# A change to a kernel

A Trainium2 kernel in raw Bass. Each change is traced through the code before it is run; then its result is given, and at the end why.

## The kernel

This version passes the check below. Parts that the changes do not touch are left out, as marked.

~~~python
import numpy as np
import concourse.bass as bass
from concourse import mybir
from concourse.alu_op_type import AluOpType as ALU
ACT = mybir.ActivationFunctionType
F32 = mybir.dt.float32
U32 = mybir.dt.uint32
I32 = mybir.dt.int32
F32R = mybir.dt.float32r
AX = mybir.AxisListType
P = 128
LN_EPS = 1e-5
MASKED = -3.0e38
class SbufMap:
    def __init__(self, nc):
        self.nc = nc
        self.at = -(-nc.sbuf_base // 32) * 32
    def region(self, nbytes):
        start, self.at = self.at, self.at + -(-nbytes // 32) * 32
        assert self.at <= self.nc.sbuf_usable_end, self.at
        return start
    def tensor(self, name, shape, dtype=F32):
        return self.inside([self.region(4 * int(np.prod(shape[1:]))), None], name, shape, dtype)
    def inside(self, cursor, name, shape, dtype=F32):
        nbytes = -(-4 * int(np.prod(shape[1:])) // 32) * 32
        t = self.nc.alloc_sbuf_tensor_at(name, shape, dtype, offset=cursor[0])
        cursor[0] += nbytes
        assert cursor[1] is None or cursor[0] <= cursor[1], name
        return t
def build(nc, x, ctxT, wqT, wkvT, woT, gateT, guT, dnT, sguT, sdnT, out):
    NB, SQ, H = x.shape
    L = ctxT.shape[0]
    C = H // P
    HD = 32
    NH = H // HD
    R = P // HD
    E = guT.shape[0]
    F = dnT.shape[1]
    FS = sdnT.shape[0]
    T = NB * SQ
    TOPK = 2
    NT = (TOPK * T + E * (P - 1)) // P
    FK = [(k, min(P, F - k)) for k in range(0, F, P)]
    FSK = [(k, min(P, FS - k)) for k in range(0, FS, P)]
    NQ = 4
    TQ = T // NQ
    BQ = NB // NQ
    SCALE = float(np.float32(1.0) / np.sqrt(np.float32(HD)))
    assert L == P and NT == 21 and NB == 8 and R == 4 and TQ == BQ * SQ
    m = SbufMap(nc)
    GU, DN = C * 2 * F, len(FK) * H
    w_exp_at = m.region(4 * E * (GU + DN))
    w_gu = nc.alloc_sbuf_tensor_at("w_gu", [P, E * GU], F32, offset=w_exp_at)
    w_dn = nc.alloc_sbuf_tensor_at("w_dn", [P, E * DN], F32, offset=w_exp_at + 4 * E * GU)
    w_shared_at = m.region(4 * (C * 2 * FS + len(FSK) * H))
# ... lines 56 to 62 left out
    ident = m.tensor("ident", [P, P])
    w_gate = m.tensor("w_gate", [P, C, E])
    small = [m.at, nc.sbuf_usable_end]
    BLK = 4
    NBLK = NB // BLK
    W = BLK * SQ
    att = [w_exp_at, w_shared_at]
    def loaded_and_split(name, shape):
        at = att[0]
        raw = m.inside(att, name, shape)
        lo = nc.alloc_sbuf_tensor_at(name + "_lo", shape, F32R, offset=at)
        return raw, (m.inside(att, name + "_hi", shape, F32R), lo)
    w_q, w_q2 = loaded_and_split("w_q", [P, C, H])
    w_kv, w_kv2 = loaded_and_split("w_kv", [P, 2 * H])
    w_o, w_o2 = loaded_and_split("w_o", [P, C, H])
    ctx, ctx2 = loaded_and_split("ctx", [P, NB, SQ])
    mask = m.inside(att, "mask", [SQ, C, SQ])
    xn = [m.inside(att, f"xn{i}", [SQ, H]) for i in range(2)]
    xnT = (m.inside(att, "xnT_hi", [P, C, W], F32R), m.inside(att, "xnT_lo", [P, C, W], F32R))
    qT = [m.inside(att, f"qT{i}", [P, C, W]) for i in range(NBLK)]
    kT = [m.inside(att, f"kT{i}", [P, C, W]) for i in range(NBLK)]
    v_sb = m.inside(att, "v_sb", [SQ, H])
    score = [m.inside(att2, f"score{r}", [SQ, C, SQ]) for r in range(R)]
    prob = [m.inside(att, f"prob{r}", [SQ, C, SQ]) for r in range(R)]
    probT = [m.inside(att, f"probT{r}", [SQ, C, SQ]) for r in range(R)]
    oT = (m.inside(att2, "oT_hi", [P, C, SQ], F32R), m.inside(att2, "oT_lo", [P, C, SQ], F32R))
    keep = [att[0], w_shared_at]
    keep_from = keep[0]
    x2n = m.inside(keep, "x2n", [SQ, H])
    x2n_all = m.inside(keep, "x2n_all", [SQ, NB, H])
    loop = [x2nT_at, x2nT_at + 4 * C * T]
    xsT = m.inside(loop, "xsT", [P, C, P])
    silu_e = m.inside(loop, "silu_e", [P, F])
    act_e = m.inside(loop, "act_e", [P, F])
    actT_e = m.inside(loop, "actT_e", [P, len(FK), P])
    y_sb = m.inside(loop, "y_sb", [P, H])
    gath = [w_shared_at, m.at]
    y_tok = m.inside(gath, "y_tok", [SQ, NB, TOPK, H])
    sb = lambda name, shape, dtype=F32: m.inside(small, name, shape, dtype)
    silu_s = [sb(f"silu_s{i}", [P, TQ]) for i in range(2)]
    actT_s = sb("actT_s", [P, len(FSK), TQ])
    xs_in = sb("xs_in", [P, H])
    zeros = xs_in
    negmax = sb("negmax", [SQ, R, C])
    rowsum = sb("rowsum", [SQ, R, C])
    rrow = sb("rrow", [SQ, R, C])
    bn1, mv1, var1, rstd1 = (sb(n, [SQ, NB, k]) for n, k in (("bn1", 6), ("mv1", 2), ("var1", 1), ("rstd1", 1)))
    bn2, mv2, var2, rstd2 = (sb(n, [SQ, NB, k]) for n, k in (("bn2", 6), ("mv2", 2), ("var2", 1), ("rstd2", 1)))
    minus_half = sb("minus_half", [SQ, 1])
    sb = lambda name, shape, dtype=F32: m.inside(keep, name, shape, dtype)
    tri = sb("tri", [SQ, SQ])
    ones = sb("ones", [SQ, P])
    down8 = sb("down8", [SQ, NB, E])
    below = sb("below", [P, E, E])
    thresh = sb("thresh", [P, E, T // P])
    tile_no = sb("tile_no", [1, NT, E])
    rt = lambda name: sb(name, [SQ, NB, E])
    logit, pexp, prb, eq, cand, oh1, oh2, prb2 = (rt(n) for n in "logit pexp prb eq cand oh1 oh2 prb2".split())
    rv = lambda name: sb(name, [SQ, NB])
    lmax, lsum, lrec, first1, first2 = (rv(n) for n in "lmax lsum lrec first1 first2".split())
    topw = m.inside(small, "topw", [SQ, TOPK, NB])
    picked = sb("picked", [SQ, NB + 1, E])
    before = sb("before", [SQ, NB + 1, E])
# ... lines 126 to 132 left out
    slot2 = rt("slot2")
    slot_i = m.inside(small, "slot_i", [SQ, TOPK, NB], U32)
    started = sb("started", [1, NT, E])
    eid_f = sb("eid_f", [1, NT])
    eid = m.inside(small, "eid", [1, NT], I32)
    bank = [nc.alloc_psum_tensor(f"bank{i}", [P, 512], F32) for i in range(8)]
    S = bank[0:4]
    A, B, CC, D = bank[4:8]
    xs_dram = nc.dram_tensor("xs_dram", [NT * P, H], F32, kind="Internal")
    ys_dram = nc.dram_tensor("ys_dram", [NT * P, H], F32, kind="Internal")
    names = (
        "x0 xrest wq wkv wo wgate ctx sgu sdnw we "
        "const zt sel zero "
        "ctx_hi ctx_lo wkv_hi wkv_lo wq_hi wq_lo wo_hi wo_lo "
        "bs1 st1 rs1a rs1b xn T1 xnT_hi xnT_lo Q QT K KT V Vs "
        "S ms mask exp rr prob PT probT O oT_hi oT_lo "
        "op x1 bs2 st2 rs2a rs2b x2n cp T2 x2T "
        "lg rt rtc lexp trip rank pos scat "
        "sg ssil sact sdn sres "
        "xin Tx xsT eg esil eact Ta aT edn ey yst fin out").split()
    s = {n: nc.alloc_semaphore(f"s_{n}") for n in names}
    s_gat = [nc.alloc_semaphore(f"s_gat{b}") for b in range(NB)]
    def chunked(b, n=H):
        return b[0:SQ, 0:n]
    def wait_alone(eng, sem, value):
        eng.wait_ge(sem, value)
        eng.nop(nofuse=True)
    with nc.Block() as block:
        @block.sync
        def _(sp):
            sp.dma_start(ctx[:, :, :], ctxT[:, :, 0:SQ]).then_inc(s["ctx"], 16)
            sp.dma_start(xres[:, 0, :], x[0]).then_inc(s["x0"], 16)
            sp.dma_start(w_kv[:, :], wkvT).then_inc(s["wkv"], 16)
            sp.dma_start(xres[:, 1:NB, :], x[1:NB].rearrange("b q d -> q b d")).then_inc(s["xrest"], 16)
            sp.dma_start(w_q[:, :, :], wqT.rearrange("(c p) d -> p c d", p=P)).then_inc(s["wq"], 16)
            sp.dma_start(w_o[:, :, :], woT.rearrange("(c p) d -> p c d", p=P)).then_inc(s["wo"], 16)
            sp.dma_start(w_gate[:, :, :], gateT).then_inc(s["wgate"], 16)
            sp.wait_ge(s["zt"], 1)
            sp.dma_start(xs_dram[:, :].rearrange("(n p) d -> p n d", p=P),
                         zeros[:, :].unsqueeze(1).to_broadcast([P, NT, H])).then_inc(s["zero"], 16)
            sp.dma_start(w_sgu[:, :, :], sguT).then_inc(s["sgu"], 16)
            def load_gu(e, sem):
                sp.dma_start(w_gu[:, e * GU:(e + 1) * GU], guT[e].rearrange("p c f -> p (c f)")).then_inc(sem, 16)
            def load_dn(e, sem):
                k2 = F // P * P
                at = w_dn[:, e * DN:(e + 1) * DN].rearrange("p (k d) -> p k d", d=H)
                sp.dma_start(at[:, 0:k2 // P, :],
                             dnT[e, 0:k2, :].rearrange("(k p) d -> p k d", p=P)).then_inc(sem, 16)
                sp.dma_start(at[0:F - k2, k2 // P, :], dnT[e, k2:F, :]).then_inc(sem, 16)
            n_early = sum(w_exp_at + 4 * (E * GU + (e + 1) * DN) <= keep_from for e in range(E))
            sp.wait_ge(s["op"], NB)
            whole = FS // P * P
            sp.dma_start(w_sdn[:, 0:whole // P, :],
                         sdnT[0:whole, :].rearrange("(k p) d -> p k d", p=P)).then_inc(s["sdnw"], 16)
            sp.dma_start(w_sdn[0:FS - whole, whole // P, :], sdnT[whole:FS, :]).then_inc(s["sdnw"], 16)
            for e in range(E):
                load_gu(e, s["we"])
            for e in range(n_early):
                load_dn(e, s["we"])
            sp.wait_ge(s["pos"], 3)
            sp.wait_ge(s["scat"], 16 * TOPK * NB)
            for e in range(n_early, E):
                load_dn(e, s["we"])
            def load_x(i):
                sp.dma_start(xs_in[:, :], xs_dram[bass.ds(i * P, P), :]).then_inc(s["xin"], 16)
            def store_y(i):
                sp.dma_start(ys_dram[bass.ds(i * P, P), :], y_sb[:, :]).then_inc(s["yst"], 16)
            load_x(0)
            sp.wait_ge(s["Tx"], 1)
            load_x(1)
            with sp.Fori(1, NT - 1) as i:
                sp.wait_ge(s["Tx"], i + 1)
                load_x(i + 1)
                sp.wait_ge(s["ey"], i)
                store_y(i - 1)
            for i in (NT - 2, NT - 1):
                sp.wait_ge(s["ey"], i + 1)
                store_y(i)
            for b in range(NB):
                sp.wait_ge(s["fin"], b + 1)
                sp.dma_start(out[b], xres[:, b, :]).then_inc(s["out"], 16)
            sp.wait_ge(s["out"], 16 * NB)
        @block.gpsimd
        def _(pool):
            cnt = [0]
            def own(ins):
                cnt[0] += 1
                ins.then_inc(s["sel"], 1)
                pool.wait_ge(s["sel"], cnt[0])
            own(pool.memset(ident[:, :], 0.0))
            pool.affine_select(out=ident[:, :], in_=ident[:, :], compare_op=ALU.not_equal, fill=1.0, base=0,
                               pattern=[[-1, P]], channel_multiplier=1).then_inc(s["const"], 1)
            pool.memset(minus_half[:, :], -0.5).then_inc(s["const"], 1)
            pool.memset(zeros[:, :], 0.0).then_inc(s["zt"], 1)
            own(pool.memset(mask[:, :, :], 0.0))
            pool.affine_select(out=mask[:, :, :], in_=mask[:, :, :], compare_op=ALU.is_ge, fill=MASKED, base=0,
                               pattern=[[0, C], [-1, SQ]], channel_multiplier=1).then_inc(s["const"], 1)
            pool.wait_ge(s["const"], 3)
            def rstd(n, stats, var, rs, mv, own_sem, done):
                pool.wait_ge(s[stats], n + 1)
                pool.tensor_scalar(var[:, n, :], mv[:, n, 1:2], LN_EPS, 1.0, ALU.add, ALU.mult).then_inc(s[own_sem], 1)
                pool.wait_ge(s[own_sem], n + 1)
                pool.tensor_tensor(rs[:, n, :], var[:, n, :], minus_half[:, :], ALU.pow).then_inc(s[done], 1)
            for n in range(NB):
                rstd(n, "st1", var1, rstd1, mv1, "rs1a", "rs1b")
            pool.wait_ge(s["wo"], 16)
            pool.tensor_copy(w_o2[0][:, :, :], w_o[:, :, :]).then_inc(s["wo_hi"], 1)
            pool.wait_ge(s["wo_hi"], 1)
            pool.tensor_tensor(w_o2[1][:, :, :], w_o[:, :, :], w_o2[0][:, :, :].bitcast(F32), ALU.subtract)\
                .then_inc(s["wo_lo"], 1)
            own(pool.memset(tri[:, :], 1.0))
            own(pool.affine_select(out=tri[:, :], in_=tri[:, :], compare_op=ALU.is_gt, fill=0.0, base=0,
                                   pattern=[[1, SQ]], channel_multiplier=-1))
            own(pool.memset(ones[:, :], 1.0))
            own(pool.iota(down8[:, :, :], [[0, NB], [-1, E]], base=E, channel_multiplier=0,
                          allow_small_or_imprecise_dtypes=True))
            own(pool.memset(below[:, :, :], 1.0))
            own(pool.affine_select(out=below[:, :, :], in_=below[:, :, :], compare_op=ALU.is_gt, fill=0.0, base=0,
                                   pattern=[[1, E], [-1, E]], channel_multiplier=0))
            own(pool.iota(thresh[:, :, :], [[0, E], [P, T // P]], base=0, channel_multiplier=0,
                          allow_small_or_imprecise_dtypes=True))
            own(pool.iota(tile_no[:, :, :], [[1, NT], [0, E]], base=0, channel_multiplier=0,
                          allow_small_or_imprecise_dtypes=True))
            pool.memset(before[:, 0:1, :], 0.0).then_inc(s["const"], 1)
            for n in range(NB):
                rstd(n, "st2", var2, rstd2, mv2, "rs2a", "rs2b")
                pool.wait_ge(s["x2n"], n + 1)
                pool.tensor_copy(x2n_all[:, n, :], x2n[:, :]).then_inc(s["cp"], 1)
            pool.wait_ge(s["zero"], 16)
            pool.wait_ge(s["cp"], NB)
            pool.wait_ge(s["pos"], 2)
            for b in range(NB):
                for k in range(TOPK):
                    pool.indirect_dma_start(
                        out=xs_dram[:, :], out_offset=bass.IndirectOffsetOnAxis(ap=slot_i[:, k, b:b + 1], axis=0),
                        in_=x2n_all[:, b, :], in_offset=None).then_inc(s["scat"], 16)
            pool.wait_ge(s["yst"], 16 * NT)
            for b in range(NB):
                for k in range(TOPK):
                    pool.indirect_dma_start(
                        out=y_tok[:, b, k, :], out_offset=None, in_=ys_dram[:, :],
                        in_offset=bass.IndirectOffsetOnAxis(ap=slot_i[:, k, b:b + 1], axis=0)).then_inc(s_gat[b], 16)
        @block.tensor
        def _(pe):
            def transposes(dst, src):
                for c in range(C):
                    ins = pe.transpose(dst[:, c * SQ:(c + 1) * SQ], src[:, c * P:(c + 1) * P], ident[0:SQ, 0:SQ])
                return ins
            def product(dst, terms, start=True, stop=True):
                passes = [(a[i], b[j]) for a, b in terms for i, j in ((1, 0), (0, 1), (0, 0))]
                for n, (a, b) in enumerate(passes):
                    ins = pe.matmul(dst, a, b, start=start and n == 0, stop=stop and n == len(passes) - 1)
                return ins
            def both(pair, *at):
                return tuple(t[at] for t in pair)
            every = slice(None)
            def t1(n, bank_):
                pe.wait_ge(s["xn"], n + 1)
                transposes(bank_, xn[n % 2]).then_inc(s["T1"], 1)
            def q_proj(k, j, bank_):
                product(bank_[:, 0:W], [(both(w_q2, every, c, slice(j * P, (j + 1) * P)), both(xnT, every, c, every))
                                        for c in range(C)]).then_inc(s["Q"], 1)
            def k_proj(k, j, bank_):
                product(bank_[:, 0:W], [(both(w_kv2, every, slice(j * P, (j + 1) * P)),
                                         both(ctx2, every, slice(k * BLK, (k + 1) * BLK), every))]).then_inc(s["K"], 1)
            def v_proj(n):
                product(A[0:SQ, :], [(both(ctx2, every, n, every), both(w_kv2, every, slice(H, 2 * H)))])\
                    .then_inc(s["V"], 1)
            def out_proj(n, first, last):
                pe.wait_ge(s["oT_hi"], n + 1)
                pe.wait_ge(s["oT_lo"], n + 1)
                ins = product(D[0:SQ, :], [(both(oT, every, c, every), both(w_o2, every, c, every))
                                           for c in range(first, last)], first == 0, last == C)
                if last == C:
                    ins.then_inc(s["op"], 1)
            def t2(n):
                pe.wait_ge(s["x2n"], n + 1)
                transposes(B, x2n).then_inc(s["T2"], 1)
            def scores(b):
                k, cols = b // BLK, slice(b % BLK * SQ, (b % BLK + 1) * SQ)
                pe.wait_ge(s["QT"], C * (k + 1))
                pe.wait_ge(s["KT"], C * (k + 1))
                for c in range(C):
                    for r in range(R):
                        rows = slice(HD * r, HD * (r + 1))
                        ins = pe.matmul(S[r][0:SQ, c * SQ:(c + 1) * SQ], qT[k][rows, c, cols], kT[k][rows, c, cols],
                                        start=True, stop=True)
                        if c == C - 1:
                            ins.then_inc(s["S"], 1)
# ... lines 322 to 335 left out
                pe.wait_ge(s["QT"], n - BLK + 1)
                t1(n, bank[n])
            pe.wait_ge(s["xnT_hi"], BLK + 1)
            pe.wait_ge(s["xnT_lo"], BLK + 1)
            v_proj(0)
            pe.wait_ge(s["xnT_hi"], NB)
            pe.wait_ge(s["xnT_lo"], NB)
            def fill(j):
                q_proj(1, j, D)
                k_proj(1, j, CC)
            fill(0)
            for b in range(NB):
                if b >= 2:
                    t2(b - 2)
                if b + 1 < NB:
                    pe.wait_ge(s["mask"], R * (b + 1))
                    scores(b + 1)
                if 1 <= b + 1 < C:
                    pe.wait_ge(s["QT"], C + b + 1)
                    if b >= 2:
                        pe.wait_ge(s["x1"], b - 1)
                    pe.wait_ge(s["KT"], C + b + 1)
                    if b >= 1:
                        pe.wait_ge(s["oT_hi"], b)
                        pe.wait_ge(s["oT_lo"], b)
                    fill(b + 1)
                for r in range(R):
                    pe.wait_ge(s["prob"], R * b + r + 1)
                    if r == 0:
                        pe.wait_ge(s["Vs"], b + 1)
                    if r == 1 and b >= 2:
                        pe.wait_ge(s["x2T"], b - 1)
                    if r >= 2:
                        pe.wait_ge(s["probT"], R * b + r - 1)
                    for c in range(C):
                        ins = pe.transpose((A, B)[r % 2][0:SQ, c * SQ:(c + 1) * SQ], prob[r][:, c, :],
                                           ident[0:SQ, 0:SQ])
                    ins.then_inc(s["PT"], 1)
                    if b >= 1 and r == 1:
                        pe.wait_ge(s["QT"], C * NBLK if b >= C - 1 else C + b + 2)
                        if b >= 2:
                            pe.wait_ge(s["x1"], b - 1)
# ... lines 378 to 381 left out
                    if b >= 1 and r == 3:
                        out_proj(b - 1, C // 2, C)
                pe.wait_ge(s["KT"], C * NBLK if b >= C - 1 else C + b + 2)
                for h in range(NH):
                    r, c = h % R, h // R
# ... lines 387 to 396 left out
            def shared_block(q):
                for j, (k, w) in enumerate(FSK):
                    n = len(FSK) * q + j
                    G, U = S[j % 2], S[2 + j % 2]
                    if j >= 2:
                        wait_alone(pe, s["sact"], n - 1)
                    for dst, f0 in ((G, k), (U, FS + k)):
                        for c in range(C):
                            ins = pe.matmul(dst[0:w, 0:TQ], w_sgu[:, c, f0:f0 + w], x2nT[:, c, bass.ds(q * TQ, TQ)],
                                            start=c == 0, stop=c == C - 1)
                    ins.then_inc(s["sg"], 1)
                pe.wait_ge(s["sdnw"], 32)
                for t in range(BQ):
                    dst = (A, D)[t]
                    for j, (k, w) in enumerate(FSK):
                        if t == 0:
                            pe.wait_ge(s["sact"], len(FSK) * q + j + 1)
                        ins = pe.matmul(dst[0:SQ, :], actT_s[0:w, j, t * SQ:(t + 1) * SQ], w_sdn[0:w, j, :],
                                        start=j == 0, stop=j == len(FSK) - 1)
                    ins.then_inc(s["sdn"], 1)
            pe.wait_ge(s["sgu"], 16)
            pe.wait_ge(s["mask"], R * NB)
            pe.wait_ge(s["x2T"], NB - 1)
            pe.wait_ge(s["x1"], NB)
            t2(NB - 1)
            shared_block(0)
            pe.wait_ge(s["x2T"], NB)
# ... lines 424 to 427 left out
                                    start=c == 0, stop=c == C - 1)
            ins.then_inc(s["lg"], 1)
            pe.wait_ge(s["sres"], BQ)
            shared_block(1)
            pe.wait_ge(s["trip"], 1)
            pe.matmul(B[0:SQ, 0:NB * E], tri[:, :], picked[:, 0:NB, :], start=True, stop=False)
            pe.matmul(B[0:SQ, 0:NB * E], ones[:, 0:SQ], before[:, 0:NB, :], start=False, stop=True).then_inc(s["rank"], 1)
            pe.matmul(CC[:, 0:E], ones[:, :], before[:, NB, :], start=True, stop=True).then_inc(s["rank"], 1)
            with pe.Fori(2, NQ) as q:
                pe.wait_ge(s["sres"], BQ * q)
                shared_block(q)
            def gate_up(i):
                pe.wait_ge(s["xsT"], i + 1)
                e = pe.value_load(eid[0:1, bass.ds(i, 1)], min_val=0, max_val=E - 1)
                for dst, f0 in ((S[0], 0), (S[1], F)):
                    for c in range(C):
                        ins = pe.matmul(dst[:, 0:F], xsT[:, c, :], w_gu[:, bass.ds(e * GU + (c * 2 * F + f0), F)],
                                        start=c == 0, stop=c == C - 1)
                    ins.then_inc(s["eg"], 1)
            def t_x(i):
                pe.wait_ge(s["xin"], 16 * i + 16)
                for c in range(C):
                    ins = pe.transpose(S[2][:, c * P:(c + 1) * P], xs_in[:, c * P:(c + 1) * P], ident[:, :])
                ins.then_inc(s["Tx"], 1)
            def down(i):
                pe.wait_ge(s["aT"], i + 1)
                e = pe.value_load(eid[0:1, bass.ds(i, 1)], min_val=0, max_val=E - 1)
                for j, (k, w) in enumerate(FK):
                    ins = pe.matmul(A[:, :], actT_e[0:w, j, :], w_dn[0:w, bass.ds(e * DN + j * H, H)],
                                    start=j == 0, stop=j == len(FK) - 1)
                ins.then_inc(s["edn"], 1)
            def t_act(i):
                pe.wait_ge(s["eact"], i + 1)
                for j, (k, w) in enumerate(FK):
                    ins = pe.transpose(S[3][0:w, j * P:(j + 1) * P], act_e[:, k:k + w], ident[:, :])
                ins.then_inc(s["Ta"], 1)
            pe.wait_ge(s["sres"], NB)
            t_x(0)
            pe.wait_ge(s["pos"], 3)
            pe.wait_ge(s["we"], 16 * 3 * E)
            gate_up(0)
            t_x(1)
            t_act(0)
            gate_up(1)
            t_x(2)
            down(0)
            t_act(1)
            with pe.Fori(2, NT - 1) as i:
                gate_up(i)
                t_x(i + 1)
                pe.wait_ge(s["ey"], i - 1)
                down(i - 1)
                t_act(i)
            gate_up(NT - 1)
            pe.wait_ge(s["ey"], NT - 2)
            down(NT - 2)
            t_act(NT - 1)
            pe.wait_ge(s["ey"], NT - 1)
            down(NT - 1)
        @block.scalar
        def _(act):
            def copy_out(dst, src, sem):
                act.activation(dst, src, ACT.Copy).then_inc(s[sem], 1)
            def as_chunks(b, w=SQ, p=P):
                return b[0:p, 0:C * w].rearrange("p (c q) -> p c q", c=C)
            def hi(dst, src, sem):
                copy_out(dst, src, sem)
            def put_xnT(n, bank_):
                act.wait_ge(s["T1"], n + 1)
                at = n % BLK * SQ
                hi(xnT[0][:, :, at:at + SQ], as_chunks(bank_), "xnT_hi")
            def put_qT(k, j, bank_):
                act.wait_ge(s["Q"], C * k + j + 1)
                copy_out(qT[k][:, j, :], bank_[:, 0:W], "QT")
            def put_kT(k, j, bank_):
                act.wait_ge(s["K"], C * k + j + 1)
                copy_out(kT[k][:, j, :], bank_[:, 0:W], "KT")
            def put_v(n):
                act.wait_ge(s["V"], n + 1)
                copy_out(v_sb[:, :], A[0:SQ, :], "Vs")
            def put_x2T(n):
                act.wait_ge(s["T2"], n + 1)
                copy_out(x2nT[:, :, n * SQ:(n + 1) * SQ], as_chunks(B), "x2T")
            def exps(b, r):
                act.wait_ge(s["mask"], R * b + r + 1)
                if b >= 1:
                    act.wait_ge(s["PT"], R * (b - 1) + r + 1)
                for c in range(C):
                    ins = act.activation(prob[r][:, c, :], score[r][:, c, :], ACT.Exp, bias=negmax[:, r, c:c + 1],
                                         accum_out=rowsum[:, r, c:c + 1])
                ins.then_inc(s["exp"], 1)
            def put_pT(b, r):
                act.wait_ge(s["PT"], R * b + r + 1)
                copy_out(probT[r][:, :, :], as_chunks((A, B)[r % 2], p=SQ), "probT")
            act.wait_ge(s["ctx"], 16)
            hi(ctx2[0][:, :, :], ctx[:, :, :], "ctx_hi")
            act.wait_ge(s["wkv"], 16)
            hi(w_kv2[0][:, :], w_kv[:, :], "wkv_hi")
            for j in range(C):
                put_kT(0, j, bank[4 + j])
            act.wait_ge(s["wq"], 16)
            hi(w_q2[0][:, :, :], w_q[:, :, :], "wq_hi")
            for n in range(BLK):
# ... lines 531 to 539 left out
            for b in range(NB):
# ... lines 541 to 545 left out
                for r in range(0, R, 2):
                    put_pT(b, r)
                    put_pT(b, r + 1)
                    if b + 1 < NB:
                        exps(b + 1, r // 2)
                act.wait_ge(s["O"], b + 1)
                hi(oT[0][:, :, :], as_chunks(CC), "oT_hi")
                if b + 1 < NB:
                    put_v(b + 1)
                    exps(b + 1, 2)
                    exps(b + 1, 3)
            def shared_silu(q):
                for j, (k, w) in enumerate(FSK):
                    act.wait_ge(s["sg"], len(FSK) * q + j + 1)
                    act.activation(silu_s[j % 2][0:w, :], S[j % 2][0:w, 0:TQ], ACT.Silu).then_inc(s["ssil"], 1)
            put_x2T(NB - 2)
            put_x2T(NB - 1)
            shared_silu(0)
            act.wait_ge(s["rt"], 1)
            act.activation(pexp[:, :, :], logit[:, :, :], ACT.Exp).then_inc(s["lexp"], 1)
            shared_silu(1)
            with act.Fori(2, NQ) as q:
                shared_silu(q)
            def put_xsT(i):
                act.wait_ge(s["Tx"], i + 1)
                copy_out(xsT[:, :, :], as_chunks(S[2], w=P), "xsT")
            def silu(i):
                act.wait_ge(s["eg"], 2 * i + 1)
                act.activation(silu_e[:, :], S[0][:, 0:F], ACT.Silu).then_inc(s["esil"], 1)
            def put_y(i, wait=True):
                act.wait_ge(s["edn"], i + 1)
                if wait:
                    act.wait_ge(s["yst"], 16 * i)
                copy_out(y_sb[:, :], A[:, :], "ey")
            act.wait_ge(s["sdn"], NB)
            put_xsT(0)
            silu(0)
            put_xsT(1)
            silu(1)
            put_xsT(2)
            put_y(0, wait=False)
            with act.Fori(2, NT - 1) as i:
                silu(i)
                put_xsT(i + 1)
                put_y(i - 1)
            silu(NT - 1)
            put_y(NT - 2)
            put_y(NT - 1)
        @block.vector
        def _(dve):
            def stats(n, bn, mv, own_sem, done):
                dve.bn_stats(bn[:, n, :], xres[:, n, :]).then_inc(s[own_sem], 1)
                dve.wait_ge(s[own_sem], n + 1)
                dve.bn_aggr(mv[:, n, :], bn[:, n, :]).then_inc(s[done], 1)
            def apply(n, dst, mv, rs, ready, done):
                dve.wait_ge(s[ready], n + 1)
                dve.tensor_scalar(dst[:, :], xres[:, n, :], mv[:, n, 0:1], rs[:, n, :],
                                  ALU.subtract, ALU.mult).then_inc(s[done], 1)
            def lo(parts, src, hi_sem, value, sem, at):
                dve.wait_ge(s[hi_sem], value)
                hi_, lo_ = (t[at] for t in parts)
                dve.tensor_tensor(lo_, src, hi_.bitcast(F32), ALU.subtract).then_inc(s[sem], 1)
            def as_chunks(b):
                return b[:, 0:C * SQ].rearrange("p (c q) -> p c q", c=C)
            def stats1(n):
                stats(n, bn1, mv1, "bs1", "st1")
            def apply1(n):
                if n >= 2:
                    dve.wait_ge(s["T1"], n - 1)
                apply(n, xn[n % 2], mv1, rstd1, "rs1b", "xn")
            def xnT_lo(n, bank_):
                at = n % BLK * SQ
                lo(xnT, as_chunks(bank_), "xnT_hi", n + 1, "xnT_lo", (slice(None), slice(None), slice(at, at + SQ)))
            def add_attention(n):
                dve.wait_ge(s["op"], n + 1)
                dve.tensor_tensor(xres[:, n, :], xres[:, n, :], D[0:SQ, :], ALU.add).then_inc(s["x1"], 1)
                dve.wait_ge(s["x1"], n + 1)
                stats(n, bn2, mv2, "bs2", "st2")
            def apply2(n):
                if n >= 1:
                    dve.wait_ge(s["cp"], n)
                    dve.wait_ge(s["T2"], n)
                apply(n, x2n, mv2, rstd2, "rs2b", "x2n")
            def masked(b, r):
                dve.wait_ge(s["S"], R * b + r + 1)
                dve.scalar_tensor_tensor(out=score[r][:, :, :].rearrange("p c k -> p (c k)"),
                                         in0=S[r][0:SQ, 0:C * SQ], scalar=SCALE,
                                         in1=mask[:, :, :].rearrange("p c k -> p (c k)"),
                                         op0=ALU.mult, op1=ALU.add).then_inc(s["ms"], 1)
                dve.wait_ge(s["ms"], R * b + r + 1)
                dve.tensor_reduce(negmax[:, r, :], score[r][:, :, :], AX.X, ALU.max, negate=True)\
                   .then_inc(s["mask"], 1)
            def normalised(b, r):
                dve.wait_ge(s["exp"], R * b + r + 1)
                dve.reciprocal(rrow[:, r, :], rowsum[:, r, :]).then_inc(s["rr"], 1)
                dve.wait_ge(s["rr"], R * b + r + 1)
                dve.tensor_tensor(prob[r][:, :, :], prob[r][:, :, :],
                                  rrow[:, r, :].unsqueeze(2).to_broadcast([SQ, C, SQ]), ALU.mult)\
                   .then_inc(s["prob"], 1)
# ... lines 645 to 679 left out
                xnT_lo(n, bank[n])
            for r in range(R):
                normalised(0, r)
            for b in range(NB):
                if b + 1 < NB:
                    for r in range(R):
                        masked(b + 1, r)
                if b >= 1:
                    add_attention(b - 1)
                if b + 1 < NB:
                    normalised(b + 1, 0)
                    normalised(b + 1, 1)
                lo(oT, as_chunks(CC), "oT_hi", b + 1, "oT_lo", (whole, whole, whole))
                if b >= 1:
                    apply2(b - 1)
                if b + 1 < NB:
                    normalised(b + 1, 2)
                    normalised(b + 1, 3)
            add_attention(NB - 1)
            apply2(NB - 1)
            def shared_act(q):
                for j, (k, w) in enumerate(FSK):
                    dve.wait_ge(s["ssil"], len(FSK) * q + j + 1)
                    dve.tensor_tensor(actT_s[0:w, j, :], S[2 + j % 2][0:w, 0:TQ], silu_s[j % 2][0:w, :], ALU.mult)\
                       .then_inc(s["sact"], 1)
                for t in range(BQ):
                    dve.wait_ge(s["sdn"], BQ * q + t + 1)
                    at = xres[:, bass.ds(q * BQ + t, 1), :].rearrange("q b d -> q (b d)")
                    dve.tensor_tensor(at, at, (A, D)[t][0:SQ, :], ALU.add).then_inc(s["sres"], 1)
            cnt = [0]
            def link(ins):
                cnt[0] += 1
                ins.then_inc(s["rtc"], 1)
                dve.wait_ge(s["rtc"], cnt[0])
            def over_e(v):
                return v.unsqueeze(2).to_broadcast([SQ, NB, E])
            def pick(p, top, first, oh):
                link(dve.tensor_reduce(top, p[:, :, :], AX.X, ALU.max))
                link(dve.tensor_tensor(eq[:, :, :], p[:, :, :], over_e(top), ALU.is_equal))
                link(dve.tensor_tensor(cand[:, :, :], eq[:, :, :], down8[:, :, :], ALU.mult))
                link(dve.tensor_reduce(first[:, :], cand[:, :, :], AX.X, ALU.max))
                link(dve.tensor_tensor(oh[:, :, :], down8[:, :, :], over_e(first[:, :]), ALU.is_equal))
# ... lines 722 to 725 left out
            link(dve.tensor_reduce(lmax[:, :], lg, AX.X, ALU.max))
            dve.tensor_tensor(logit[:, :, :], lg, over_e(lmax[:, :]), ALU.subtract).then_inc(s["rt"], 1)
            dve.wait_ge(s["lexp"], 1)
            link(dve.tensor_reduce(lsum[:, :], pexp[:, :, :], AX.X, ALU.add))
# ... lines 730 to 742 left out
            dve.wait_ge(s["rank"], 2)
            link(dve.tensor_copy(count[:, :], CC[:, 0:E]))
            link(dve.tensor_tensor(overs[:, :, :], count[:, :].unsqueeze(2).to_broadcast([P, E, T // P]),
                                   thresh[:, :, :], ALU.is_gt))
            link(dve.tensor_reduce(tiles[:, :], overs[:, :, :], AX.X, ALU.add))
            link(dve.tensor_tensor(tilesb[:, :, :], tiles[:, :].unsqueeze(1).to_broadcast([P, E, E]),
                                   below[:, :, :], ALU.mult))
            link(dve.tensor_reduce(base[:, :], tilesb[:, :, :], AX.X, ALU.add))
            link(dve.scalar_tensor_tensor(out=slot[:, :, :], in0=base[0:SQ, :].unsqueeze(1).to_broadcast([SQ, NB, E]),
                                          scalar=float(P), in1=B[0:SQ, 0:NB * E].rearrange("p (b e) -> p b e", e=E),
                                          op0=ALU.mult, op1=ALU.add))
            link(dve.tensor_tensor(slot1[:, :, :], slot[:, :, :], oh1[:, :, :], ALU.mult))
            link(dve.tensor_tensor(slot2[:, :, :], slot[:, :, :], oh2[:, :, :], ALU.mult))
            with nc.allow_low_precision(reason="slots are whole numbers under 2^24, exact in both types"):
                dve.tensor_reduce(slot_i[:, 0, :], slot1[:, :, :], AX.X, ALU.add).then_inc(s["pos"], 1)
                dve.tensor_reduce(slot_i[:, 1, :], slot2[:, :, :], AX.X, ALU.add).then_inc(s["pos"], 1)
            link(dve.tensor_tensor(started[:, :, :], tile_no[:, :, :], base[0:1, :].unsqueeze(1).to_broadcast([1, NT, E]),
                                   ALU.is_ge))
            link(dve.tensor_reduce(eid_f[:, :], started[:, :, :], AX.X, ALU.add))
            dve.tensor_scalar(eid[:, :], eid_f[:, :], -1.0, None, ALU.add).then_inc(s["pos"], 1)
            with dve.Fori(2, NQ) as q:
                shared_act(q)
            def expert_act(i):
                dve.wait_ge(s["esil"], i + 1)
                dve.wait_ge(s["eg"], 2 * i + 2)
                dve.tensor_tensor(act_e[:, :], S[1][:, 0:F], silu_e[:, :], ALU.mult).then_inc(s["eact"], 1)
                dve.wait_ge(s["Ta"], i + 1)
                whole, rest = F // P, F % P
                dve.tensor_copy(actT_e[:, 0:whole, :], S[3][:, 0:whole * P].rearrange("p (k t) -> p k t", k=whole))
                dve.tensor_copy(actT_e[0:rest, whole, :], S[3][0:rest, whole * P:(whole + 1) * P]).then_inc(s["aT"], 1)
            expert_act(0)
            with dve.Fori(1, NT) as i:
                expert_act(i)
            for b in range(NB):
                dve.wait_ge(s_gat[b], 16 * TOPK)
                link(dve.scalar_tensor_tensor(out=xres[:, b, :], in0=y_tok[:, b, 0, :], scalar=topw[:, 0, b:b + 1],
                                              in1=xres[:, b, :], op0=ALU.mult, op1=ALU.add))
                dve.scalar_tensor_tensor(out=xres[:, b, :], in0=y_tok[:, b, 1, :], scalar=topw[:, 1, b:b + 1],
                                         in1=xres[:, b, :], op0=ALU.mult, op1=ALU.add).then_inc(s["fin"], 1)
def kernel(x, ctx_512, L0_xattn_Wq, L0_xattn_Wkv_expand, L0_xattn_Wout, L0_ffn_gate_weight,
           L0_ffn_gate_up_weights, L0_ffn_down_weights, L0_ffn_shared_gate_up, L0_ffn_shared_down):
    import concourse.bacc as bacc
    from concourse.bass_utils import run_bass_kernel_spmd
    def by_rows(w):
        t = np.swapaxes(np.asarray(w), -1, -2)
        t = t.reshape(*t.shape[:-2], t.shape[-2] // P, P, t.shape[-1])
        return np.swapaxes(t, -3, -2)
    arrays = {
        "x": x,
# ... lines 792 to 803 left out
    args = [nc.dram_tensor(n, a.shape, F32, kind="ExternalInput").ap() for n, a in arrays.items()]
    out = nc.dram_tensor("out", x.shape, F32, kind="ExternalOutput").ap()
# ... lines 806 to 809 left out
~~~

## The check

Each version is built for the chip and then run in the instruction-level simulator with its race detector on. The run must end, and the outputs must be finite and agree with the reference within bounds. A version can fail by a data race, a semaphore race, a deadlock, NaN or inf, wrong values, a read of memory that it has not written, or a refusal by the build. The simulator fills memory that was never written with NaN and refuses most reads of bytes that still belong to an earlier tile.

## Change 1, to the kernel above

~~~diff
--- before.py
+++ after.py
@@ -91,11 +91,15 @@
     x2n = m.inside(keep, "x2n", [SQ, H])
     x2n_all = m.inside(keep, "x2n_all", [SQ, NB, H])
     loop = [x2nT_at, x2nT_at + 4 * C * T]
-    xsT = m.inside(loop, "xsT", [P, C, P])
+    pair = lambda cursor, name, shape: tuple(m.inside(cursor, f"{name}_{part}", shape, F32R) for part in ("hi", "lo"))
+    xsT = pair(loop, "xsT", [P, C, P])
     silu_e = m.inside(loop, "silu_e", [P, F])
-    act_e = m.inside(loop, "act_e", [P, F])
-    actT_e = m.inside(loop, "actT_e", [P, len(FK), P])
+    act_e = m.inside(loop, "act_e", [P, len(FK) * P])
+    actT_e = pair(loop, "actT_e", [P, len(FK), P])
     y_sb = m.inside(loop, "y_sb", [P, H])
+    parts = [w_shared_at, w_shared_at + 4 * (C * 2 * FS + len(FSK) * H)]
+    gu2 = pair(parts, "gu", [P, C, 2 * F])
+    dn2 = pair(parts, "dn", [P, len(FK), H])
     gath = [w_shared_at, m.at]
     y_tok = m.inside(gath, "y_tok", [SQ, NB, TOPK, H])
     sb = lambda name, shape, dtype=F32: m.inside(small, name, shape, dtype)
@@ -149,7 +153,7 @@
         "op x1 bs2 st2 rs2a rs2b x2n cp T2 x2T "
         "lg rt rtc lexp trip rank pos scat "
         "sg ssil sact sdn sres "
-        "xin Tx xsT eg esil eact Ta aT edn ey yst fin out").split()
+        "pad pad_act xin Tx xs_hi xs_lo gu_hi gu_lo dn_hi dn_lo dn_lo2 eg esil eact Ta aT_hi aT_lo edn ey yst fin out").split()
     s = {n: nc.alloc_semaphore(f"s_{n}") for n in names}
     s_gat = [nc.alloc_semaphore(f"s_gat{b}") for b in range(NB)]
     def chunked(b, n=H):
@@ -266,6 +270,21 @@
                     pool.indirect_dma_start(
                         out=xs_dram[:, :], out_offset=bass.IndirectOffsetOnAxis(ap=slot_i[:, k, b:b + 1], axis=0),
                         in_=x2n_all[:, b, :], in_offset=None).then_inc(s["scat"], 16)
+            def dn_lo_rest(i):
+                pool.wait_ge(s["dn_hi"], len(FK) * (i + 1))
+                e = pool.value_load(eid[0:1, bass.ds(i, 1)], min_val=0, max_val=E - 1)
+                for j, (k, w) in enumerate(FK):
+                    if j >= 1:
+                        pool.tensor_tensor(dn2[1][0:w, j, :], w_dn[0:w, bass.ds(e * DN + j * H, H)],
+                                           dn2[0][0:w, j, :].bitcast(F32), ALU.subtract).then_inc(s["dn_lo2"], 1)
+            pool.wait_ge(s["sdn"], NB)
+            rest = FK[-1][1]
+            for t in (dn2[0], dn2[1]):
+                pool.memset(t[rest:P, len(FK) - 1, :].bitcast(F32), 0.0).then_inc(s["pad"], 1)
+            pool.wait_ge(s["pad"], 2)
+            dn_lo_rest(0)
+            with pool.Fori(1, NT) as i:
+                dn_lo_rest(i)
             pool.wait_ge(s["yst"], 16 * NT)
             for b in range(NB):
                 for k in range(TOPK):
@@ -345,11 +364,11 @@
                 k_proj(1, j, CC)
             fill(0)
             for b in range(NB):
-                if b >= 2:
-                    t2(b - 2)
                 if b + 1 < NB:
                     pe.wait_ge(s["mask"], R * (b + 1))
                     scores(b + 1)
+                if b >= 2:
+                    t2(b - 2)
                 if 1 <= b + 1 < C:
                     pe.wait_ge(s["QT"], C + b + 1)
                     if b >= 2:
@@ -437,12 +456,15 @@
                 pe.wait_ge(s["sres"], BQ * q)
                 shared_block(q)
             def gate_up(i):
-                pe.wait_ge(s["xsT"], i + 1)
-                e = pe.value_load(eid[0:1, bass.ds(i, 1)], min_val=0, max_val=E - 1)
-                for dst, f0 in ((S[0], 0), (S[1], F)):
-                    for c in range(C):
-                        ins = pe.matmul(dst[:, 0:F], xsT[:, c, :], w_gu[:, bass.ds(e * GU + (c * 2 * F + f0), F)],
-                                        start=c == 0, stop=c == C - 1)
+                pe.wait_ge(s["xs_hi"], i + 1)
+                pe.wait_ge(s["xs_lo"], i + 1)
+                for c in range(C):
+                    pe.wait_ge(s["gu_hi"], C * i + c + 1)
+                    pe.wait_ge(s["gu_lo"], C * i + c + 1)
+                    for n, (x_, w_) in enumerate(((0, 1), (0, 0), (1, 0))):
+                        for dst, f0 in ((S[0], 0), (S[1], F)):
+                            ins = pe.matmul(dst[:, 0:F], xsT[x_][:, c, :], gu2[w_][:, c, f0:f0 + F],
+                                            start=c == 0 and n == 0, stop=c == C - 1 and n == 2)
                     ins.then_inc(s["eg"], 1)
             def t_x(i):
                 pe.wait_ge(s["xin"], 16 * i + 16)
@@ -450,23 +472,27 @@
                     ins = pe.transpose(S[2][:, c * P:(c + 1) * P], xs_in[:, c * P:(c + 1) * P], ident[:, :])
                 ins.then_inc(s["Tx"], 1)
             def down(i):
-                pe.wait_ge(s["aT"], i + 1)
-                e = pe.value_load(eid[0:1, bass.ds(i, 1)], min_val=0, max_val=E - 1)
-                for j, (k, w) in enumerate(FK):
-                    ins = pe.matmul(A[:, :], actT_e[0:w, j, :], w_dn[0:w, bass.ds(e * DN + j * H, H)],
-                                    start=j == 0, stop=j == len(FK) - 1)
-                ins.then_inc(s["edn"], 1)
+                pe.wait_ge(s["aT_hi"], i + 1)
+                pe.wait_ge(s["aT_lo"], i + 1)
+                for j in range(len(FK)):
+                    pe.wait_ge(s["dn_hi"], len(FK) * i + j + 1)
+                    if j == 0:
+                        pe.wait_ge(s["dn_lo"], i + 1)
+                    else:
+                        pe.wait_ge(s["dn_lo2"], (len(FK) - 1) * i + j)
+                    product(A[:, :], [(both(actT_e, every, j, every), both(dn2, every, j, every))],
+                            j == 0, j == len(FK) - 1).then_inc(s["edn"], 1)
             def t_act(i):
                 pe.wait_ge(s["eact"], i + 1)
-                for j, (k, w) in enumerate(FK):
-                    ins = pe.transpose(S[3][0:w, j * P:(j + 1) * P], act_e[:, k:k + w], ident[:, :])
+                for j in range(len(FK)):
+                    ins = pe.transpose(S[3][:, j * P:(j + 1) * P], act_e[:, j * P:(j + 1) * P], ident[:, :])
                 ins.then_inc(s["Ta"], 1)
             pe.wait_ge(s["sres"], NB)
             t_x(0)
-            pe.wait_ge(s["pos"], 3)
-            pe.wait_ge(s["we"], 16 * 3 * E)
             gate_up(0)
             t_x(1)
+            pe.wait_ge(s["pad"], 2)
+            pe.wait_ge(s["pad_act"], 1)
             t_act(0)
             gate_up(1)
             t_x(2)
@@ -566,30 +592,55 @@
             shared_silu(1)
             with act.Fori(2, NQ) as q:
                 shared_silu(q)
-            def put_xsT(i):
+            def xs_hi(i):
                 act.wait_ge(s["Tx"], i + 1)
-                copy_out(xsT[:, :, :], as_chunks(S[2], w=P), "xsT")
+                hi(xsT[0][:, :, :], as_chunks(S[2], w=P), "xs_hi")
+            def gu_hi(i, c, first=False):
+                e = act.value_load(eid[0:1, bass.ds(i, 1)], min_val=0, max_val=E - 1)
+                if not first:
+                    act.wait_ge(s["eg"], C * (i - 1) + c + 1)
+                hi(gu2[0][:, c, :], w_gu[:, bass.ds(e * GU + c * 2 * F, 2 * F)], "gu_hi")
+            def dn_hi(i, first=False):
+                e = act.value_load(eid[0:1, bass.ds(i, 1)], min_val=0, max_val=E - 1)
+                for j, (k, w) in enumerate(FK):
+                    if not first:
+                        act.wait_ge(s["edn"], len(FK) * (i - 1) + j + 1)
+                    hi(dn2[0][0:w, j, :], w_dn[0:w, bass.ds(e * DN + j * H, H)], "dn_hi")
             def silu(i):
-                act.wait_ge(s["eg"], 2 * i + 1)
+                act.wait_ge(s["eg"], C * (i + 1))
                 act.activation(silu_e[:, :], S[0][:, 0:F], ACT.Silu).then_inc(s["esil"], 1)
             def put_y(i, wait=True):
-                act.wait_ge(s["edn"], i + 1)
+                act.wait_ge(s["edn"], len(FK) * (i + 1))
                 if wait:
                     act.wait_ge(s["yst"], 16 * i)
                 copy_out(y_sb[:, :], A[:, :], "ey")
+            def aT_hi(i):
+                act.wait_ge(s["Ta"], i + 1)
+                hi(actT_e[0][:, :, :], S[3][:, 0:len(FK) * P].rearrange("p (k t) -> p k t", t=P), "aT_hi")
+            def step(i, first=False, second=False):
+                for c in range(C - 1):
+                    gu_hi(i + 1, c)
+                silu(i)
+                gu_hi(i + 1, C - 1)
+                xs_hi(i + 1)
+                if not first:
+                    put_y(i - 1, wait=not second)
+                dn_hi(i, first=first)
+                aT_hi(i)
             act.wait_ge(s["sdn"], NB)
-            put_xsT(0)
-            silu(0)
-            put_xsT(1)
-            silu(1)
-            put_xsT(2)
-            put_y(0, wait=False)
+            act.wait_ge(s["pos"], 3)
+            act.wait_ge(s["we"], 16 * 3 * E)
+            xs_hi(0)
+            for c in range(C):
+                gu_hi(0, c, first=True)
+            step(0, first=True)
+            step(1, second=True)
             with act.Fori(2, NT - 1) as i:
-                silu(i)
-                put_xsT(i + 1)
-                put_y(i - 1)
+                step(i)
             silu(NT - 1)
             put_y(NT - 2)
+            dn_hi(NT - 1)
+            aT_hi(NT - 1)
             put_y(NT - 1)
         @block.vector
         def _(dve):
@@ -605,8 +656,8 @@
                 dve.wait_ge(s[hi_sem], value)
                 hi_, lo_ = (t[at] for t in parts)
                 dve.tensor_tensor(lo_, src, hi_.bitcast(F32), ALU.subtract).then_inc(s[sem], 1)
-            def as_chunks(b):
-                return b[:, 0:C * SQ].rearrange("p (c q) -> p c q", c=C)
+            def as_chunks(b, w=SQ):
+                return b[:, 0:C * w].rearrange("p (c q) -> p c q", c=C)
             def stats1(n):
                 stats(n, bn1, mv1, "bs1", "st1")
             def apply1(n):
@@ -689,9 +740,9 @@
                 if b + 1 < NB:
                     normalised(b + 1, 0)
                     normalised(b + 1, 1)
-                lo(oT, as_chunks(CC), "oT_hi", b + 1, "oT_lo", (whole, whole, whole))
                 if b >= 1:
                     apply2(b - 1)
+                lo(oT, as_chunks(CC), "oT_hi", b + 1, "oT_lo", (whole, whole, whole))
                 if b + 1 < NB:
                     normalised(b + 1, 2)
                     normalised(b + 1, 3)
@@ -762,17 +813,38 @@
             dve.tensor_scalar(eid[:, :], eid_f[:, :], -1.0, None, ALU.add).then_inc(s["pos"], 1)
             with dve.Fori(2, NQ) as q:
                 shared_act(q)
+            def xs_lo(i):
+                lo(xsT, as_chunks(S[2], P), "xs_hi", i + 1, "xs_lo", (whole, whole, whole))
+            def gu_lo(i, c):
+                e = dve.value_load(eid[0:1, bass.ds(i, 1)], min_val=0, max_val=E - 1)
+                lo(gu2, w_gu[:, bass.ds(e * GU + c * 2 * F, 2 * F)], "gu_hi", C * i + c + 1, "gu_lo", (whole, c, whole))
+            def dn_lo(i):
+                e = dve.value_load(eid[0:1, bass.ds(i, 1)], min_val=0, max_val=E - 1)
+                lo(dn2, w_dn[:, bass.ds(e * DN, H)], "dn_hi", len(FK) * i + 1, "dn_lo", (whole, 0, whole))
             def expert_act(i):
                 dve.wait_ge(s["esil"], i + 1)
-                dve.wait_ge(s["eg"], 2 * i + 2)
-                dve.tensor_tensor(act_e[:, :], S[1][:, 0:F], silu_e[:, :], ALU.mult).then_inc(s["eact"], 1)
-                dve.wait_ge(s["Ta"], i + 1)
-                whole, rest = F // P, F % P
-                dve.tensor_copy(actT_e[:, 0:whole, :], S[3][:, 0:whole * P].rearrange("p (k t) -> p k t", k=whole))
-                dve.tensor_copy(actT_e[0:rest, whole, :], S[3][0:rest, whole * P:(whole + 1) * P]).then_inc(s["aT"], 1)
-            expert_act(0)
-            with dve.Fori(1, NT) as i:
+                dve.tensor_tensor(act_e[:, 0:F], S[1][:, 0:F], silu_e[:, :], ALU.mult).then_inc(s["eact"], 1)
+            def aT_lo(i):
+                lo(actT_e, S[3][:, 0:len(FK) * P].rearrange("p (k t) -> p k t", t=P), "aT_hi", i + 1, "aT_lo",
+                   (whole, whole, whole))
+            def step_e(i):
+                for c in range(C - 1):
+                    gu_lo(i + 1, c)
                 expert_act(i)
+                gu_lo(i + 1, C - 1)
+                xs_lo(i + 1)
+                dn_lo(i)
+                aT_lo(i)
+            dve.memset(act_e[:, F:len(FK) * P], 0.0).then_inc(s["pad_act"], 1)
+            xs_lo(0)
+            for c in range(C):
+                gu_lo(0, c)
+            step_e(0)
+            with dve.Fori(1, NT - 1) as i:
+                step_e(i)
+            expert_act(NT - 1)
+            dn_lo(NT - 1)
+            aT_lo(NT - 1)
             for b in range(NB):
                 dve.wait_ge(s_gat[b], 16 * TOPK)
                 link(dve.scalar_tensor_tensor(out=xres[:, b, :], in0=y_tok[:, b, 0, :], scalar=topw[:, 0, b:b + 1],
~~~

### Trace

1. Hunks in order.
- Tensors: `xsT`, `actT_e` become F32R hi/lo pairs in `loop`; `act_e` widens to `len(FK)*P`; new pairs `gu2`, `dn2` lie over the shared-weight region.
- Semaphores: `aT` and the wait use of `xsT` go; pad, pad_act, xs_*, gu_*, dn_*, dn_lo2, aT_hi and aT_lo come.
- Pool: `dn_lo_rest`, and two memsets of `dn2` pad rows.
- PE attention: `t2(b-2)` moves behind `scores(b+1)`.
- PE experts: `gate_up`, `down` use pairs, `t_act` the wider `act_e`; banks S[0], S[1], S[3], A; `eg` counts C per tile, `edn` counts len(FK).
- ACT: `xs_hi`, `gu_hi`, `dn_hi`, `aT_hi`, `step`.
- DVE: `as_chunks` gains a width; `apply2` moves before `lo(oT…)`; the lo halves, `step_e` and a pad memset come.

2. Sizes. H is not printed; S[2] holds C*P columns of a 512-wide bank, so C ≤ 4. With NT == 21, E = 8 and SQ = 112 give (1792+1016)//128 = 21, a consistent guess. FK is not known either. `loop` holds 4*C*T = 14336 bytes under that guess. With three FK chunks and F near 350 the new contents are 4096 + 1400 + 1536 + 3072 + 2048 = 12152, which fits.
For `parts`, the need is 64F + 4096*len(FK) against 32FS + 2048*len(FSK), at C=4. If FS = 2F = 704 both sides are 34816. F and FS are not shown, so this total cannot be formed; it stays a build risk.

3. Who owned the `parts` bytes before? `w_sgu` and `w_sdn` (declared in lines left out) were read by PE in `shared_block`. ACT writes `gu2` after `act.wait_ge(s["sdn"], NB)`, Pool memsets after `pool.wait_ge(s["sdn"], NB)`. sdn goes up BQ per quarter, so 8 is the last down product. The Trainium skill's TensorE page states that matmuls complete in program order, so all earlier shared reads are over. The same wait covers x2nT, over which `xsT` and `act_e` lie; DVE's memset of `act_e` follows `shared_act`'s own sdn waits up to 8. Later `y_tok` overwrites the region, behind `yst` 16*NT, hence behind the last `ey` and `edn`.

4. Is every padded byte written? F % P is nonzero, since the passing code DMAs `F - k2` rows. `act_e[:, F:…]` is zeroed by DVE (pad_act) and `dn2` rows rest..127 of the last chunk by Pool (pad 2). PE waits both before `t_act(0)`, so before any transpose or down reads them. `expert_act` writes only 0:F and ACT/Pool only 0:w of the last chunk, so the zeros last all 21 tiles. Pad products are 0*0.
Is the Pool memset's start partition legal? It starts at `rest`. If rest is 96 or 64 this is quadrant aligned; the value is not printed, and the Trainium skill does not say what start partitions Pool accepts. Left as a risk.

5. `eid` reads. ACT waits pos 3 and we 16*3*E before its first hi. DVE wrote eid without waiting on itself, but `xs_lo(0)` waits xs_hi 1, which ACT raises after pos 3; only then comes `gu_lo(0,0)`'s value_load. Pool waits dn_hi len(FK)*(i+1) directly before its load. Weights are read by DVE behind gu_hi or dn_hi, hence behind `we`. PE no longer reads eid or w_gu, so its dropped waits leave nothing open.

6. gu2 reuse. Tile 0: gu_hi(0,c) needs no wait. Tile i+1: `eg` ≥ C*i+c+1, raised after the last of the three passes on chunk c for both banks. PE had waited gu_lo for that chunk, so DVE's read of the old hi is over too. gu_lo(i+1,c) then waits gu_hi C*(i+1)+c+1. For i=19, c=3 this is eg 80 and gu_hi 84; PE's last wait is 4*20+3+1 = 84. Counts agree.

7. dn2 reuse. dn_hi(i) chunk j waits edn len*(i-1)+j+1. DVE writes lo chunk 0 after dn_hi len*i+1; Pool writes chunks ≥ 1 after dn_hi len*(i+1). PE waits dn_lo i+1 for j=0 and dn_lo2 (len-1)*i+j otherwise. With len=3, i=20, j=2: 42 = 21*2. One engine increments each semaphore, so no foreign increment can meet a wait. Pool's operands all lie in SBUF, which it may access.

8. PSUM banks.
- S[2]: t_x(i+2) follows gate_up(i+1), which waits xs_hi and xs_lo i+2. DVE reads after ACT through the xs_hi wait, so two readers do not collide (the PSUM page names even read against read as a collision).
- S[0], S[1]: DVE's removed `eg` wait is covered by esil, since `silu` waits eg C*(i+1). gate_up(i+1) follows t_act(i), which waits eact i+1.
- S[3]: t_act(i) follows down(i-1), which waits aT_hi and aT_lo i; aT_lo waits aT_hi.
- A: down(i) follows ey i; put_y waits edn len*(i+1).
Each accumulation group has its own bank and opens with one start, so S[0] and S[1] may be interleaved.

9. SBUF reuse in `loop`. xs_hi(i+1) needs Tx i+2, after gate_up(i) in PE order. actT_e is rewritten after Ta i+1, after down(i-1). act_e(i+1) needs esil i+2, so eg of gate_up(i+1), issued after t_act(i). y_sb: put_y(i) waits yst 16*i, and only tile 0 skips it, in `step(1, second=True)`.

10. Can the expert loop lock? Trip 0: PE gate_up(0), t_x(1), t_act(0); ACT gu_hi(1,0..2), silu(0), gu_hi(1,3), xs_hi(1), dn_hi(0), aT_hi(0); DVE gu_lo in the same order, expert_act(0), gu_lo, xs_lo, dn_lo, aT_lo. t_act(0) needs only eact 1. Trip 1: gate_up(1), t_x(2), down(0), t_act(1); ACT put_y(0) sits after xs_hi(2), which needs t_x(2), loaded by SP after Tx 2.
Middle i: xs_hi(i+1) needs Tx i+2, ahead of down(i-1); down(i-1) needs ey i-1 from step(i-1). dn_hi(i) then waits down(i-1), and aT_hi(i) waits t_act(i), all behind it on PE. SP stores i-1 after loading i+1, and t_x(i+1) uses that load.
Last: silu(20), put_y(19), dn_hi(20), aT_hi(20), put_y(20) match gate_up(20), down(19), t_act(20), down(20). No cycle.

11. Attention moves. PE `t2(b-2)` later: its x2n wait is met by apply2(b-2) in DVE trip b-1, and `scores(b+1)` needs masks of b, also DVE trip b-1. DVE trip b: masked(b+1) needs scores(b+1), no longer blocked by t2; apply2(b-1) waits T2 b-1, from t2(b-2) of PE trip b, ahead of any use of oT_lo b+1. B is still protected by `x2T` ≥ b-1 before r=1. CC is refilled or used by out_proj(b) only behind oT_lo b+1, wherever lo stands. At b=7 apply2(6) needs T2 6, given by t2(5) in that trip. ACT lines 541-545 and PE lines 387-396 are left out; the printed waits show no cycle.

12. Arithmetic: xhi*wlo + xhi*whi + xlo*whi drops only lo*lo, the pattern `product` already uses. Operand pairs in `gate_up` and `down` are all F32R, and pool/DVE lo uses the bitcast as before.

13. Weighing: no race, lock or unwritten read was found. What remains is refusal by the build: the `parts` size or the memset starting at partition `rest`. The riskiest new access is the overlay of dn2/gu2 on the shared weights, closed by `act.wait_ge(s["sdn"], NB)` and Pool's twin of it. The forecast is a pass.

Verdict before the run: it passes the check (chance of passing: 77 in 100).

### Result

The version passed the check.

## Why change 1 passed

A near version failed with a data race:

~~~text
RaceCondition: Serialization hazard (Pool instruction with Q7 core 0 writing SBUF partitions 96-111 then Pool instruction with Q7 core 6 writing SBUF partitions 96-111): the earlier instruction is Pool instruction #80 and engine Pool is only synchronized with Pool instructions through #62 when the current instruction issues; two Q7 cores both reading, or both writing, the same 16 SBUF partitions at the same time can corrupt data and hang the Pool engine (seen on trn2 hardware). Make the Pool engine wait for the earlier instruction's completion before it issues the current one.
Earlier instruction:
[cut]
~~~

From that version to this one:

~~~diff
--- before.py
+++ after.py
@@ -154,5 +154,5 @@
         "lg rt rtc lexp trip rank pos scat "
         "sg ssil sact sdn sres "
-        "pad xin Tx xs_hi xs_lo gu_hi gu_lo dn_hi dn_lo dn_lo2 eg esil eact Ta aT_hi aT_lo edn ey yst fin out").split()
+        "pad pad_act xin Tx xs_hi xs_lo gu_hi gu_lo dn_hi dn_lo dn_lo2 eg esil eact Ta aT_hi aT_lo edn ey yst fin out").split()
     s = {n: nc.alloc_semaphore(f"s_{n}") for n in names}
     s_gat = [nc.alloc_semaphore(f"s_gat{b}") for b in range(NB)]
@@ -282,4 +282,5 @@
             for t in (dn2[0], dn2[1]):
                 pool.memset(t[rest:P, len(FK) - 1, :].bitcast(F32), 0.0).then_inc(s["pad"], 1)
+            pool.wait_ge(s["pad"], 2)
             dn_lo_rest(0)
             with pool.Fori(1, NT) as i:
@@ -491,5 +492,6 @@
             gate_up(0)
             t_x(1)
-            pe.wait_ge(s["pad"], 3)
+            pe.wait_ge(s["pad"], 2)
+            pe.wait_ge(s["pad_act"], 1)
             t_act(0)
             gate_up(1)
@@ -834,5 +836,5 @@
                 dn_lo(i)
                 aT_lo(i)
-            dve.memset(act_e[:, F:len(FK) * P], 0.0).then_inc(s["pad"], 1)
+            dve.memset(act_e[:, F:len(FK) * P], 0.0).then_inc(s["pad_act"], 1)
             xs_lo(0)
             for c in range(C):
~~~

The easiest place to break lies on Pool's own queue. `pool.memset(t[rest:P, len(FK) - 1, :].bitcast(F32), 0.0)` starts at partition `rest`; the near version's message has Q7 core 0 writing partitions 96-111, so `rest` is 96 there, with cores counted from the operand's start. The next Pool compute, `pool.tensor_tensor(dn2[1][0:w, j, :], ...)`, starts at partition 0. Where `w` is 128, its core 6 writes 96-111 as well.

The deciding rule is the message's: two Q7 cores must not both write the same 16 partitions at one time, and Pool must wait for the earlier instruction. The Trainium skill's GPSIMD page agrees that consecutive Pool instructions are no barrier between cores. `pool.wait_ge(s["dn_hi"], ...)` does not help, since ACT's increments do not follow the memsets.

This version adds `pool.wait_ge(s["pad"], 2)` before `dn_lo_rest(0)`. The near version lacked it. The message names neither instruction by line, but the two memsets are the only printed Pool compute that starts away from partition 0, so #80 is one of them; the only Pool compute after them is the subtract in `dn_lo_rest`. DVE's memset moves to `pad_act`, because under the shared `pad` a count of 2 could be met by DVE and one Pool memset. PE then waits both semaphores. The chip was not run.

The trace in hindsight. The forecast was right. No step that the forecast rests on proves false. Two wordings are loose: step 10's "t_act(0) needs only eact 1" passes over the `pad` and `pad_act` waits that PE takes just before it, and step 11 names CC for `out_proj`, which reads `oT` and writes D. Steps 6 to 10 settle the expert loop's counts, and step 4 the zeroed pad rows, but step 4 quotes only PE's wait on `pad`. No step tests the two Pool memsets against the subtract that follows them on the same engine, which is where the near version broke, so Pool's own `pad` wait went unexplained. The result settles, for the build and simulator, step 2's `parts` space and step 4's memset start partition. Step 2 guessed SQ, E, F and FS; step 11 rested partly on left-out lines.

To carry over. When a change adds Pool compute instructions whose operands start at different partitions, check that Pool waits for the earlier one's completion wherever two of its cores would touch the same 16 partitions, and that only those increments can meet the wait.
